# DLRM forward pass: embedding lookups, pairwise dot products, top network

A Trainium2 kernel in raw Bass, and a series of changes to it. Each change is traced through the code, then its result is given.

The kernel turns 512 samples, in four tiles of 128, into scores. The lookups in 26 tables are split two ways: small "hot" tables are looked up by one-hot matmuls with the table split into `table_hi` and `table_lo`, and the other tables are gathered by indirect DMA and transposed through `turn_ps`; both fill `features_t`. For each piece of samples, `products` puts dot products into one half of `gram_ps`, the scalar and vector engines copy the four 32-partition quadrants into `pairs`, and `fold` merges the late columns. `layer1`, `layer1_relu`, `layer2` and `score` then run the top network through `layer1_ps`, `layer2_ps` and, for the last tile, freed PSUM regions. Each engine has its own program, and counted semaphores such as `gram_done`, `pairs_act`, `folded`, `layer1_out` and `layer2_biased` order them.

## The inputs

The reference program's inputs, by name, type and shape:

~~~text
r_dense_features: float32 [512, 128]
ids: int32 [512, 26]
tbl_0: float32 [1250, 128]
tbl_1: float32 [1000, 128]
tbl_2: float32 [1250, 128]
tbl_3: float32 [1250, 128]
tbl_4: float32 [12500, 128]
tbl_5: float32 [1250, 128]
tbl_6: float32 [125000, 128]
tbl_7: float32 [1000, 128]
tbl_8: float32 [12500, 128]
tbl_9: float32 [1250, 128]
tbl_10: float32 [1250, 128]
tbl_11: float32 [1250, 128]
tbl_12: float32 [12500, 128]
tbl_13: float32 [1000, 128]
tbl_14: float32 [12500, 128]
tbl_15: float32 [12500, 128]
tbl_16: float32 [1000, 128]
tbl_17: float32 [12500, 128]
tbl_18: float32 [1250, 128]
tbl_19: float32 [1000, 128]
tbl_20: float32 [1250, 128]
tbl_21: float32 [1000, 128]
tbl_22: float32 [12500, 128]
tbl_23: float32 [1000, 128]
tbl_24: float32 [1250, 128]
tbl_25: float32 [1000, 128]
W_top1: float32 [607, 512]
b_top1: float32 [512]
W_top2: float32 [512, 256]
b_top2: float32 [256]
W_top3: float32 [256, 1]
~~~

## The kernel

This version passes the check below.

~~~python
from contextlib import ExitStack
import numpy as np
import concourse.bass as bass
from concourse import mybir
F32 = mybir.dt.float32
F32R = mybir.dt.float32r
I32 = mybir.dt.int32
I16 = mybir.dt.int16
ALU = mybir.AluOpType
ACT = mybir.ActivationFunctionType
TABLES = 26
FEATURES = TABLES + 1
SLOTS = 32
COLUMNS = 14
PAIR_PARTS = 4
HOT_GROUPS = ((0,), (2, 3), (1, 7), (13, 16), (19, 21), (23, 25))
GROUP_PARTS = (10, 10, 8, 8, 8, 8)
HOT = tuple(i for group in HOT_GROUPS for i in group)
HOT_PARTS = tuple(parts for group, parts in zip(HOT_GROUPS, GROUP_PARTS) for i in group)
GATHERED = tuple(i for i in range(TABLES) if i not in HOT)
PIECE_PARTS = 4
def group_cuts(g):
    if g == 0:
        return ((0, 2), (2, 4), (6, 4))
    return tuple((c, min(PIECE_PARTS, GROUP_PARTS[g] - c)) for c in range(0, GROUP_PARTS[g], PIECE_PARTS))
PIECES_HOT = [(g, t, c, count) for g in range(len(HOT_GROUPS)) for c, count in group_cuts(g) for t in range(len(HOT_GROUPS[g]))]
PARTS = [(g, c) for g in range(len(HOT_GROUPS)) for c in range(GROUP_PARTS[g])]
UNIT, BLOCK = 32, 64
TOGETHER = 4
UNITS_PER_TILE = 4
GROUPS = 3
SINGLE = len(GATHERED) - GROUPS * TOGETHER
PASSES = 1 + UNITS_PER_TILE
GATHERS = SINGLE + UNITS_PER_TILE * GROUPS
TURN_BEHIND = {(1, 4): 0, (1, 9): 1, (2, 3): 2, (2, 7): 3, (3, 3): 4, (3, 7): 5, (4, 3): 6, (4, 7): 7, (5, 3): 8, (5, 7): 9}
LOW_BEHIND = ((0, 1), (0, 3), (0, 5), (0, 7), (0, 9), (1, 0), (1, 2), (1, 4), (1, 5), (1, 7), (1, 9), (2, 0), (2, 2), (2, 5), (2, 7), (3, 0), (3, 2), (3, 5), (3, 7), (4, 0), (4, 2), (4, 5), (4, 7), (5, 0), (5, 2))
WARM = (4, 3)
FEATURE_OF = (0, *(1 + i for i in HOT), *(1 + i for i in GATHERED))
def pair_places():
    for k in range(4):
        for g in range(SLOTS):
            for i in range(PAIR_PARTS):
                c = 4 * i + k
                if g >= FEATURES or c >= COLUMNS:
                    yield 32 * k + g, i, None, False
                elif c + 1 <= g <= c + 13:
                    yield 32 * k + g, i, (c, g), False
                elif c + COLUMNS < FEATURES and g != c + COLUMNS:
                    yield 32 * k + g, i, (min(g, c + COLUMNS), max(g, c + COLUMNS)), True
                else:
                    yield 32 * k + g, i, None, False
FREE_ROWS = ((27, 5, 0, 4), (59, 5, 0, 4), (91, 5, 0, 3), (64, 64, 3, 1), (123, 5, 0, 3))
def dense_places():
    return [(p, i) for row, rows, part, parts in FREE_ROWS for i in range(part, part + parts) for p in range(row, row + rows)]
PIECES = [(n * BLOCK, BLOCK) for n in range(8)]
def sample_order():
    return [first + (2 * h + a) * (size // 4) + q for first, size in PIECES for q in range(size // 4) for a in range(2) for h in range(2)]
def pieces_through(sample):
    return sum(first + count <= sample for first, count in PIECES)
def pass_of(u):
    return PASSES * (u // UNITS_PER_TILE) + 1 + u % UNITS_PER_TILE
def dlrm_program(nc, ids, gathered_tables, hot_ids, hot_tables, dense_t, dense_f, w_pairs, w_dense, w2, columns, last_rows, late_rows, y):
    dim, batch = dense_f.shape
    P = 128
    tiles, units, blocks = batch // P, batch // UNIT, batch // BLOCK
    tile_blocks, quads = P // BLOCK, BLOCK // 4
    hidden1, hidden2 = w_pairs.shape[2], w2.shape[1]
    n1, n2 = hidden1 // P, hidden2 // P
    n_hot, n_groups, n_pieces = len(HOT), len(HOT_GROUPS), len(PIECES_HOT)
    piece_ring, ids_ring, rows_ring, hot_ring = 8, 3, 9, 8
    passes = tiles * PASSES
    widest = max(GROUPS, SINGLE)
    assert hidden1 == 512 and 1 + n_hot + len(GATHERED) == FEATURES
    with ExitStack() as ctx:
        def sbuf(name, shape, dt=F32):
            return ctx.enter_context(nc.sbuf_tensor(name, shape, dt))
        def psum(name, shape):
            return ctx.enter_context(nc.psum_tensor(name, shape, F32))
        def sem(name):
            return ctx.enter_context(nc.semaphore(name))
        ids_sb = sbuf("ids_sb", [P, tiles + 1, GATHERS], I32)
        row_at = sbuf("row_at", [P, tiles, GATHERS], I32)
        rows = sbuf("rows", [P, rows_ring, widest, dim])
        dense_sb = sbuf("dense_sb", [P, batch])
        features_t = sbuf("features_t", [P, batch // 2, SLOTS, 2])
        pairs = sbuf("pairs", [P, 2, 2, PAIR_PARTS, P])
        late_sb = sbuf("late_sb", [P, PAIR_PARTS], I32)
        w_pairs_sb = sbuf("w_pairs_sb", [P, PAIR_PARTS, hidden1])
        w_dense_sb = sbuf("w_dense_sb", [P, 2, hidden1])
        w2_sb = sbuf("w2_sb", [P, n1, hidden2])
        b1_sb = sbuf("b1_sb", [P, n1])
        last_rows_sb = sbuf("last_rows_sb", [P, 2, hidden2])
        hidden1_t = sbuf("hidden1_t", [P, n1, P])
        biased2 = sbuf("biased2", [P, hidden2])
        weighed2 = sbuf("weighed2", [P, 2, hidden2])
        ones = sbuf("ones", [1, P])
        y_columns = sbuf("y_columns", [P, tiles])
        y_rows = sbuf("y_rows", [tiles, P])
        ident = sbuf("ident", [P, P])
        row_ids = sbuf("row_ids", [P, 2, max(GROUP_PARTS)])
        hot_ids_sb = sbuf("hot_ids_sb", [P, ids_ring, 2, batch], I16)
        table_sb = sbuf("table_sb", [P, piece_ring, PIECE_PARTS * dim])
        table_hi = sbuf("table_hi", [P, piece_ring, PIECE_PARTS * dim], F32R)
        table_lo = sbuf("table_lo", [P, piece_ring, PIECE_PARTS * dim], F32R)
        one_hot = sbuf("one_hot", [P, hot_ring, 2, batch], F32R)
        turn_ps = psum("turn_ps", [P, 2, 512])
        gram_ps = psum("gram_ps", [P, 2, quads, 2 * SLOTS])
        layer1_ps = psum("layer1_ps", [P, 512])
        layer2_ps = psum("layer2_ps", [P, 512])
        first_ids_in, ids_in, dense_in, rows_found = sem("first_ids_in"), sem("ids_in"), sem("dense_in"), sem("rows_found")
        hot_ids_in = [sem(f"hot_ids_in{g}") for g in range(n_groups)]
        piece_in = [sem(f"piece_in{q}") for q in range(n_pieces)]
        weights_in, pair_weights_in, dense_weights_in = sem("weights_in"), sem("pair_weights_in"), sem("dense_weights_in")
        w_summed, w_joined = sem("w_summed"), sem("w_joined")
        slots_zeroed, pairs_zeroed = sem("slots_zeroed"), sem("pairs_zeroed")
        ones_made = sem("ones_made")
        ident_zeroed, ident_made, row_ids_made = sem("ident_zeroed"), sem("ident_made"), sem("row_ids_made")
        hi_made, hi_banked, lo_made, one_hot_made = sem("hi_made"), sem("hi_banked"), sem("lo_made"), sem("one_hot_made")
        part_used, hot_placed, last_placed = sem("part_used"), sem("hot_placed"), sem("last_placed")
        dense_joined = [sem(f"dense_joined{t}") for t in range(tiles)]
        rows_in = [sem(f"rows_in{p}") for p in range(passes)]
        last_rows_in = sem("last_rows_in")
        turned, placed = sem("turned"), sem("placed")
        dense_placed = sem("dense_placed")
        gram_done, pairs_act, pairs_dve, folded = sem("gram_done"), sem("pairs_act"), sem("pairs_dve"), sem("folded")
        layer1_done, layer1_out = sem("layer1_done"), sem("layer1_out")
        layer2_done, layer2_biased = sem("layer2_done"), sem("layer2_biased")
        y_out, y_turned, y_copied, y_stored = sem("y_out"), sem("y_turned"), sem("y_copied"), sem("y_stored")
        n_other_loads = 4
        n_w_runs = sum(d == 0 or dense_places()[d - 1] != (p - 1, i) for d, (p, i) in enumerate(dense_places()[:dim]))
        first_gathered = 1 + n_hot
        def samples_of(p):
            t, h = p // PASSES, p % PASSES - 1
            return (t * P, P) if h < 0 else (t * P + h * UNIT, UNIT)
        def gathers_of(p):
            return SINGLE if p % PASSES == 0 else GROUPS
        def tables_of(p):
            return SINGLE if p % PASSES == 0 else GROUPS * TOGETHER
        def pass_columns(p):
            first, size = samples_of(p)
            at = first_gathered if size == P else first_gathered + SINGLE
            return features_t[:, first // 2:(first + size) // 2, at:at + tables_of(p), :]
        def turned_pass(p):
            first, size = samples_of(p)
            return turn_ps[:, p % 2, 0:tables_of(p) * size].rearrange("p (s b two) -> p b s two", two=2, b=size // 2)
        last_turned = turn_ps[:, passes % 2, 0:UNIT * TOGETHER]
        def pair_block(n, j, k):
            count = len(range(k, COLUMNS, 4))
            first, size = PIECES[n]
            nq = size // 4
            b = first % P + nq * j
            at = FEATURES * (j % 2)
            src = gram_ps[32 * j:32 * j + FEATURES, n % 2, 0:nq, at:at + 2 * COLUMNS].rearrange("p q (h c) -> p h c q", h=2)
            return pairs[32 * k:32 * k + FEATURES, first // P % 2, :, 0:count, b:b + nq], src[:, :, k:k + 4 * (count - 1) + 1:4, :]
        def quadrants_of_act(n):
            return (0, 1)
        def hot_bank(g, t):
            return gram_ps[:, g % 2, t * quads // 2:(t + 1) * quads // 2, :].rearrange("p q c -> p (q c)")
        hi_banks = [layer1_ps[:, :], layer2_ps[:, :]]
        def row_id(g, c):
            return row_ids[:, int(GROUP_PARTS[g] != GROUP_PARTS[-1]), c:c + 1]
        def tables_through(g):
            return sum(len(group) for group in HOT_GROUPS[:g + 1])
        def hot_table(g, t):
            return tables_through(g) - len(HOT_GROUPS[g]) + t
        def parts_through(g, c):
            return PARTS.index((g, c)) + 1
        def piece_uses(q):
            g, t, first, count = PIECES_HOT[q]
            return parts_through(g, first + count - 1)
        def pieces_of(g):
            return [q for q, piece in enumerate(PIECES_HOT) if piece[0] == g]
        def piece_columns(of, q, c=None):
            g, t, first, count = PIECES_HOT[q]
            span = slice(0, count * dim) if c is None else slice((c - first) * dim, (c - first + 1) * dim)
            return of[:, q % piece_ring, span]
        def piece_with(g, t, c):
            return [q for q, (pg, pt, first, count) in enumerate(PIECES_HOT) if (pg, pt) == (g, t) and first <= c < first + count][0]
        def one_hot_at(g, c):
            return one_hot[:, PARTS.index((g, c)) % hot_ring, :, :]
        layer1_at = [layer1_ps[:, m * P:(m + 1) * P] for m in range(n1)]
        last_layer2_at = gram_ps[:, 0, 0:hidden2 // (2 * SLOTS), :].rearrange("p q c -> p (q c)")
        layer2_at = [layer2_ps[:, t % 2 * hidden2:(t % 2 + 1) * hidden2] for t in range(tiles - 1)] + [last_layer2_at]
        spare = gram_ps[:, 0, quads // 2:quads // 2 + 2, :].rearrange("p q c -> p (q c)")
        last_layer1_at = [layer1_ps[:, 0:P], turn_ps[:, 0, 0:P], turn_ps[:, 1, 0:P], spare]
        y_rows_at = layer1_ps[0:tiles, P:2 * P]
        def piece_in_memory(q):
            g, t, first, count = PIECES_HOT[q]
            at = (sum(HOT_PARTS[:hot_table(g, t)]) + first) * dim
            return hot_tables[:, at:at + count * dim]
        with nc.Block() as block:
            @block.sync
            def _(sp):
                def load_hot_ids(g):
                    first, size = hot_table(g, 0), len(HOT_GROUPS[g])
                    if g >= ids_ring:
                        sp.wait_ge(one_hot_made, parts_through(g - ids_ring, GROUP_PARTS[g - ids_ring] - 1))
                    sp.dma_start(hot_ids_sb[:, g % ids_ring, 0:size, :], hot_ids[:, first:first + size, :]).then_inc(hot_ids_in[g], 16)
                def load_piece(q):
                    if q >= piece_ring:
                        sp.wait_ge(lo_made, q - piece_ring + 1)
                    sp.dma_start(piece_columns(table_sb, q), piece_in_memory(q)).then_inc(piece_in[q], 16)
                sp.dma_start(ids_sb[:, 0:2, :], ids[:, 0:2, :]).then_inc(first_ids_in, 16)
                for q in pieces_of(0):
                    load_piece(q)
                for g in range(1, n_groups):
                    load_hot_ids(g)
                    for q in pieces_of(g):
                        load_piece(q)
                    if g == 1:
                        sp.dma_start(ids_sb[:, 2:, :], ids[:, 2:, :]).then_inc(ids_in, 16)
                    if g == 3:
                        sp.dma_start(w_dense_sb[:, :, :], w_dense).then_inc(dense_weights_in, 16)
                        sp.dma_start(dense_sb[:, :], dense_f).then_inc(dense_in, 16)
                        sp.dma_start(w_pairs_sb[:, :, :], w_pairs).then_inc(pair_weights_in, 16)
                sp.dma_start(w2_sb[:, :, :], w2.rearrange("(c p) n -> p c n", p=P)).then_inc(weights_in, 16)
                sp.dma_start(last_rows_sb[:, :, :], last_rows.broadcast_to([P, 2, hidden2])).then_inc(weights_in, 16)
                sp.dma_start(b1_sb[:, :], columns).then_inc(weights_in, 16)
                sp.dma_start(late_sb[:, :], late_rows).then_inc(weights_in, 16)
                def join_dense(t):
                    at = 0
                    for row, rows_, part, parts in FREE_ROWS:
                        sp.dma_start(pairs[row:row + rows_, t % 2, 0, part:part + parts, :],
                                     dense_t[at:at + rows_ * parts, t * P:(t + 1) * P].rearrange("(i r) b -> r i b", i=parts)
                                     ).then_inc(dense_joined[t], 16)
                        at += rows_ * parts
                sp.wait_ge(w_summed, 1)
                sp.wait_ge(pair_weights_in, 16)
                for d, (p, i) in enumerate(dense_places()[:dim]):
                    if d == 0 or dense_places()[d - 1] != (p - 1, i):
                        run = 1
                        while d + run < dim and dense_places()[d + run] == (p + run, i):
                            run += 1
                        sp.dma_start(w_pairs_sb[p:p + run, i, :], w_dense_sb[d:d + run, 0, :]).then_inc(w_joined, 16)
                sp.wait_ge(pairs_zeroed, 1)
                join_dense(0)
                join_dense(1)
                for t in range(tiles - 2):
                    sp.wait_ge(layer1_done, (t + 1) * n1)
                    join_dense(t + 2)
                sp.wait_ge(y_copied, 1)
                sp.dma_start(y.rearrange("(t p) o -> t (p o)", p=P), y_rows[:, :]).then_inc(y_stored, 16)
                sp.wait_ge(y_stored, 16)
            @block.gpsimd
            def _(pool):
                nc.gpsimd.memset(ident[:, :], 0.0).then_inc(ident_zeroed, 1)
                for kind, parts in enumerate((GROUP_PARTS[-1], max(GROUP_PARTS))):
                    nc.gpsimd.iota(row_ids[:, kind, 0:parts], pattern=[[1, parts]], base=0, channel_multiplier=parts,
                                   allow_small_or_imprecise_dtypes=True).then_inc(row_ids_made, 1)
                pool.wait_ge(ident_zeroed, 1)
                nc.gpsimd.affine_select(out=ident[:, :], in_=ident[:, :], compare_op=ALU.not_equal, fill=1.0,
                                        base=0, pattern=[[-1, P]], channel_multiplier=1).then_inc(ident_made, 1)
                nc.gpsimd.memset(features_t[:, batch // 4:, FEATURES:SLOTS, :], 0.0).then_inc(slots_zeroed, 1)
                nc.gpsimd.memset(pairs[:, :, 1, :, :], 0.0).then_inc(pairs_zeroed, 1)
                for t in range(tiles):
                    pool.wait_ge(rows_found, 1 + min(t, 1))
                    for h in range(PASSES):
                        p = PASSES * t + h
                        if p >= rows_ring:
                            pool.wait_ge(turned, p - rows_ring + 1)
                        for m in range(gathers_of(p)):
                            at = m if h == 0 else SINGLE + (h - 1) * GROUPS + m
                            pool.indirect_dma_start(rows[:, p % rows_ring, m, :], None, gathered_tables,
                                                    bass.IndirectOffsetOnAxis(ap=row_at[:, t, at:at + 1], axis=0)
                                                    ).then_inc(last_rows_in if t == tiles - 1 and at == GATHERS - 1
                                                               else rows_in[p], 16)
            @block.scalar
            def _(act):
                act.dma_start(hot_ids_sb[:, 0, 0:1, :], hot_ids[:, 0:1, :]).then_inc(hot_ids_in[0], 16)
                def place_pass(p):
                    act.wait_ge(turned, p + 1)
                    act.copy(pass_columns(p), turned_pass(p)).then_inc(placed, 1)
                def place_last_pass():
                    p, most = passes - 1, TOGETHER * (GROUPS - 1)
                    act.wait_ge(turned, p + 1)
                    act.copy(pass_columns(p)[:, :, 0:most, :], turned_pass(p)[:, :, 0:most, :]).then_inc(placed, 1)
                    act.wait_ge(turned, p + 2)
                    act.copy(pass_columns(p)[:, :, most:, :], last_turned.rearrange("p (s b two) -> p b s two", two=2, s=TOGETHER)).then_inc(placed, 1)
                def split(these):
                    for q in these:
                        act.wait_ge(piece_in[q], 16)
                        if q >= piece_ring:
                            act.wait_ge(part_used, piece_uses(q - piece_ring))
                        nc.scalar.activation(piece_columns(table_hi, q), piece_columns(table_sb, q), ACT.Copy).then_inc(hi_made, 1)
                    for q in these:
                        if q >= 2:
                            act.wait_ge(lo_made, q - 1)
                        act.wait_ge(hi_made, q + 1)
                        nc.scalar.activation(hi_banks[q % 2][:, 0:PIECES_HOT[q][3] * dim], piece_columns(table_hi, q).bitcast(F32),
                                             ACT.Copy).then_inc(hi_banked, 1)
                def place_hot(g):
                    act.wait_ge(part_used, parts_through(g, GROUP_PARTS[g] - 1))
                    for first, end in ((0, BLOCK), (BLOCK, batch)) if g == n_groups - 1 else ((0, batch),):
                        for t in range(1 if g == n_groups - 1 else len(HOT_GROUPS[g])):
                            act.copy(features_t[:, first // 2:end // 2, 1 + hot_table(g, t), :],
                                     hot_bank(g, t)[:, first:end].rearrange("p (b two) -> p b two", two=2)).then_inc(hot_placed, 1)
                turn_in = {place: p for place, p in TURN_BEHIND.items()}
                for q in pieces_of(0):
                    split([q])
                split(pieces_of(1)[0:2])
                split(pieces_of(1)[2:4])
                place_hot(0)
                split(pieces_of(1)[4:])
                split(pieces_of(2)[:2])
                place_pass(turn_in[1, 4])
                split(pieces_of(2)[2:])
                place_pass(turn_in[1, 9])
                split(pieces_of(3)[:2])
                for g in range(2, n_groups):
                    place_hot(g - 1)
                    if g + 1 < n_groups:
                        split(pieces_of(g + 1)[2:])
                    if (g, 3) in turn_in:
                        place_pass(turn_in[g, 3])
                    if g + 2 < n_groups:
                        split(pieces_of(g + 2)[:2])
                    if g == n_groups - 1:
                        place_hot(g)
                    place_pass(turn_in[g, 7])
                def pairs_of_act(n, quadrants=(0, 1)):
                    act.wait_ge(gram_done, n + 1)
                    for j in quadrants:
                        for k in range(4):
                            last = act.copy(*pair_block(n, j, k))
                    if j == quadrants_of_act(n)[-1]:
                        last.then_inc(pairs_act, 1)
                def layer1_relu(t, at):
                    if t >= 1:
                        act.wait_ge(layer2_done, t)
                    for m in range(n1):
                        if t < tiles - 1:
                            act.wait_ge(layer1_done, (t + 1) * n1)
                        else:
                            act.wait_ge(layer1_done, t * n1 + m + 1)
                        nc.scalar.activation(hidden1_t[:, m, :], at[m], ACT.Relu, bias=b1_sb[:, m:m + 1]).then_inc(layer1_out, 1)
                act.wait_ge(weights_in, 16 * n_other_loads)
                act.wait_ge(pairs_zeroed, 1)
                pairs_of_act(0)
                pairs_of_act(1)
                place_pass(PASSES * 2)
                place_pass(pass_of(8))
                pairs_of_act(2)
                place_pass(pass_of(9))
                pairs_of_act(3)
                layer1_relu(0, layer1_at)
                place_pass(pass_of(10))
                pairs_of_act(4)
                place_pass(pass_of(11))
                layer1_relu(1, layer1_at)
                place_pass(PASSES * 3)
                pairs_of_act(5, (0,))
                place_pass(pass_of(12))
                place_pass(pass_of(13))
                pairs_of_act(5, (1,))
                pairs_of_act(6, (0,))
                place_pass(pass_of(14))
                pairs_of_act(6, (1,))
                place_last_pass()
                layer1_relu(2, layer1_at)
                pairs_of_act(7)
                layer1_relu(tiles - 1, last_layer1_at)
                act.wait_ge(y_turned, 1)
                act.copy(y_rows[:, :], y_rows_at).then_inc(y_copied, 1)
            @block.vector
            def _(dve):
                nc.vector.memset(features_t[:, 0:batch // 4, FEATURES:SLOTS, :], 0.0).then_inc(slots_zeroed, 1)
                nc.vector.memset(ones[:, :], 1.0).then_inc(ones_made, 1)
                dve.wait_ge(first_ids_in, 16)
                nc.vector.tensor_tensor(row_at[:, 0, :], ids_sb[:, 1, :], ids_sb[:, 0, :], ALU.add).then_inc(rows_found, 1)
                dve.wait_ge(row_ids_made, 2)
                def find_other_rows():
                    dve.wait_ge(ids_in, 16)
                    starts = ids_sb[:, 0:1, :].broadcast_to([P, tiles - 1, GATHERS])
                    nc.vector.tensor_tensor(row_at[:, 1:, :], ids_sb[:, 2:, :], starts, ALU.add).then_inc(rows_found, 1)
                def low_part(q):
                    dve.wait_ge(hi_banked, q + 1)
                    if q >= piece_ring:
                        dve.wait_ge(part_used, piece_uses(q - piece_ring))
                    nc.vector.tensor_tensor(piece_columns(table_lo, q), piece_columns(table_sb, q),
                                            hi_banks[q % 2][:, 0:PIECES_HOT[q][3] * dim], ALU.subtract).then_inc(lo_made, 1)
                def one_hot_part(g, c):
                    size = len(HOT_GROUPS[g])
                    if c == 0:
                        dve.wait_ge(hot_ids_in[g], 16)
                    if parts_through(g, c) > hot_ring:
                        dve.wait_ge(part_used, parts_through(g, c) - hot_ring)
                    nc.vector.tensor_scalar(one_hot_at(g, c)[:, 0:size, :], hot_ids_sb[:, g % ids_ring, 0:size, :], row_id(g, c),
                                            None, ALU.is_equal).then_inc(one_hot_made, 1)
                def sum_dense_weights():
                    dve.wait_ge(dense_weights_in, 16)
                    nc.vector.tensor_tensor(w_dense_sb[:, 0, :], w_dense_sb[:, 0, :], w_dense_sb[:, 1, :], ALU.add).then_inc(w_summed, 1)
                for g in range(n_groups):
                    for c in range(GROUP_PARTS[g]):
                        one_hot_part(g, c)
                        if (g, c) in LOW_BEHIND:
                            low_part(LOW_BEHIND.index((g, c)))
                        if (g, c) == (1, 8):
                            find_other_rows()
                        if (g, c) == (4, 1):
                            sum_dense_weights()
                dve.wait_ge(dense_in, 16)
                nc.vector.tensor_copy(features_t[:, :, 0, :], dense_sb[:, :].rearrange("p (b two) -> p b two", two=2)).then_inc(dense_placed, 1)
                dve.wait_ge(part_used, len(PARTS))
                for first, end in ((0, BLOCK), (BLOCK, batch)):
                    nc.vector.tensor_copy(features_t[:, first // 2:end // 2, n_hot, :],
                                          hot_bank(n_groups - 1, 1)[:, first:end].rearrange("p (b two) -> p b two", two=2)).then_inc(last_placed, 1)
                def pairs_of_dve(n):
                    dve.wait_ge(gram_done, n + 1)
                    for j in [j for j in range(4) if j not in quadrants_of_act(n)]:
                        for k in range(4):
                            last = nc.vector.tensor_copy(*pair_block(n, j, k))
                    last.then_inc(pairs_dve, 1)
                def fold(n):
                    dve.wait_ge(pairs_act, n + 1)
                    dve.wait_ge(pairs_dve, n + 1)
                    first, size = PIECES[n]
                    dve.wait_ge(dense_joined[first // P], 16 * len(FREE_ROWS))
                    b = first % P
                    both = pairs[:, first // P % 2, :, :, b:b + size]
                    late = late_sb[:, :].rearrange("p (i o) -> p i o", o=1).broadcast_to([P, PAIR_PARTS, size])
                    nc.vector.copy_predicated(both[:, 0], late, both[:, 1]).then_inc(folded, 1)
                def score(t):
                    dve.wait_ge(layer2_done, t + 1)
                    biased = layer2_at[t]
                    if t < tiles - 1:
                        nc.vector.tensor_tensor(biased2[:, :], layer2_at[t], last_rows_sb[:, 0, :], ALU.add).then_inc(layer2_biased, 1)
                        dve.wait_ge(layer2_biased, t + 1)
                        biased = biased2[:, :]
                    nc.vector.scalar_tensor_tensor(weighed2[:, t % 2, :], biased, 0.0, last_rows_sb[:, 1, :], ALU.max, ALU.mult,
                                                   accum_out=y_columns[:, t:t + 1]).then_inc(y_out, 1)
                dve.wait_ge(weights_in, 16 * n_other_loads)
                dve.wait_ge(pairs_zeroed, 1)
                pairs_of_dve(0)
                pairs_of_dve(1)
                fold(0)
                fold(1)
                pairs_of_dve(2)
                fold(2)
                pairs_of_dve(3)
                fold(3)
                pairs_of_dve(4)
                fold(4)
                score(0)
                pairs_of_dve(5)
                fold(5)
                score(1)
                pairs_of_dve(6)
                fold(6)
                pairs_of_dve(7)
                fold(7)
                score(2)
                score(3)
            @block.tensor
            def _(pe):
                def turn_pass(p):
                    if p >= 2:
                        pe.wait_ge(placed, p - 1)
                    pe.wait_ge(rows_in[p], 16 * gathers_of(p))
                    for m in range(gathers_of(p)):
                        last = nc.tensor.transpose(turn_ps[:, p % 2, m * P:(m + 1) * P], rows[:, p % rows_ring, m, :], ident[:, :])
                    last.then_inc(turned, 1)
                def turn_last_pass():
                    p = passes - 1
                    pe.wait_ge(placed, p - 1)
                    pe.wait_ge(rows_in[p], 16 * (GROUPS - 1))
                    for m in range(GROUPS - 1):
                        last = nc.tensor.transpose(turn_ps[:, p % 2, m * P:(m + 1) * P], rows[:, p % rows_ring, m, :], ident[:, :])
                    last.then_inc(turned, 1)
                    pe.wait_ge(placed, p)
                    pe.wait_ge(last_rows_in, 16)
                    nc.tensor.transpose(last_turned, rows[:, p % rows_ring, GROUPS - 1, :], ident[:, :]).then_inc(turned, 1)
                def products(n):
                    first, size = PIECES[n]
                    if n < 2:
                        pe.wait_ge(slots_zeroed, 2)
                        pe.wait_ge(dense_placed, 1)
                        pe.wait_ge(hot_placed, n_hot - 1 + n)
                        pe.wait_ge(last_placed, 1 + n)
                    pe.wait_ge(placed, pass_of((first + size) // UNIT - 1) + 1 + (first + size == batch))
                    if n >= 2:
                        pe.wait_ge(pairs_act, n - 1)
                        pe.wait_ge(pairs_dve, n - 1)
                    for q in range(size // 4):
                        for h in range(2):
                            two = first // 2 + 2 * q
                            last = nc.tensor.matmul(gram_ps[64 * h:64 * h + SLOTS + FEATURES, n % 2, q, 0:2 * FEATURES],
                                                    features_t[:, two:two + 2, :, h].rearrange("p a s -> p (a s)")[:, 0:SLOTS + FEATURES],
                                                    features_t[:, two:two + 2, 0:FEATURES, h], start=True, stop=True)
                    last.then_inc(gram_done, 1)
                def layer1_pairs(t, m, at):
                    pe.wait_ge(folded, pieces_through((t + 1) * P))
                    for i in range(PAIR_PARTS):
                        last = nc.tensor.matmul(at[m], w_pairs_sb[:, i, m * P:(m + 1) * P], pairs[:, t % 2, 0, i, :],
                                                start=(i == 0), stop=(i == PAIR_PARTS - 1))
                    last.then_inc(layer1_done, 1)
                def layer1(t, parts):
                    if t >= 1:
                        pe.wait_ge(layer1_out, t * n1)
                    for m in parts:
                        layer1_pairs(t, m, layer1_at)
                def layer2(t):
                    if 1 <= t < tiles - 1:
                        pe.wait_ge(layer2_biased, t)
                    for i in range(n1):
                        if t == tiles - 1:
                            pe.wait_ge(layer1_out, t * n1 + i + 1)
                        elif i == 0:
                            pe.wait_ge(layer1_out, (t + 1) * n1)
                        last = nc.tensor.matmul(layer2_at[t], hidden1_t[:, i, :], w2_sb[:, i, :],
                                                start=(i == 0 and t < tiles - 1), stop=(i == n1 - 1))
                    last.then_inc(layer2_done, 1)
                def last_bias():
                    pe.wait_ge(pairs_act, len(PIECES) - 1)
                    pe.wait_ge(pairs_dve, len(PIECES) - 1)
                    pe.wait_ge(weights_in, 16 * n_other_loads)
                    pe.wait_ge(ones_made, 1)
                    nc.tensor.matmul(last_layer2_at, ones[:, :], last_rows_sb[0:1, 0, :], start=True, stop=False)
                pe.wait_ge(ident_made, 1)
                for copies in WARM:
                    idents = ident[:, :].rearrange("p (o c) -> p o c", o=1).broadcast_to([P, copies, P])
                    nc.tensor.matmul(turn_ps[:, 1, 0:copies * P], ident[:, :], idents, start=True, stop=True)
                for g, c in PARTS:
                    if c == 0 and g >= 2:
                        pe.wait_ge(hot_placed, tables_through(g - 2))
                    pe.wait_ge(one_hot_made, parts_through(g, c))
                    for t in range(len(HOT_GROUPS[g])):
                        q = piece_with(g, t, c)
                        if c == PIECES_HOT[q][2]:
                            pe.wait_ge(hi_made, q + 1)
                            pe.wait_ge(lo_made, q + 1)
                        nc.tensor.matmul(hot_bank(g, t), piece_columns(table_hi, q, c), one_hot_at(g, c)[:, t, :],
                                         start=(c == 0), stop=False)
                        last = nc.tensor.matmul(hot_bank(g, t), piece_columns(table_lo, q, c), one_hot_at(g, c)[:, t, :],
                                                start=False, stop=(c == GROUP_PARTS[g] - 1))
                    last.then_inc(part_used, 1)
                    if (g, c) in TURN_BEHIND:
                        turn_pass(TURN_BEHIND[g, c])
                products(0)
                products(1)
                turn_pass(PASSES * 2)
                turn_pass(pass_of(8))
                products(2)
                turn_pass(pass_of(9))
                products(3)
                pe.wait_ge(w_joined, 16 * n_w_runs)
                layer1(0, (0, 1, 2, 3))
                turn_pass(pass_of(10))
                products(4)
                layer2(0)
                turn_pass(pass_of(11))
                layer1(1, (0, 1, 2, 3))
                turn_pass(PASSES * 3)
                products(5)
                turn_pass(pass_of(12))
                turn_pass(pass_of(13))
                layer2(1)
                products(6)
                turn_pass(pass_of(14))
                layer1(2, (0, 1))
                turn_last_pass()
                layer1(2, (2, 3))
                products(7)
                layer2(2)
                last_bias()
                for m in range(n1):
                    layer1_pairs(tiles - 1, m, last_layer1_at)
                layer2(tiles - 1)
                pe.wait_ge(y_out, tiles)
                nc.tensor.transpose(y_rows_at, y_columns[:, :], ident[:, :]).then_inc(y_turned, 1)
def kernel(**inputs):
    import numpy as _np
    import concourse.bacc as _bacc
    from concourse import mybir as _mybir
    from concourse.bass_utils import run_bass_kernel_spmd as _run
    nc = _bacc.Bacc("TRN2", target_bir_lowering=False, num_devices=1)
    arrays = {}
    def give(name, a):
        a = _np.ascontiguousarray(a)
        arrays[f"in_{name}"] = a
        return nc.dram_tensor(f"in_{name}", a.shape, _mybir.dt.from_np(a.dtype), kind="ExternalInput").ap()
    w1 = _np.asarray(inputs["W_top1"])
    dim = inputs["r_dense_features"].shape[1]
    pair_row = {}
    for a in range(FEATURES):
        for b in range(a + 1, FEATURES):
            pair_row[a, b] = dim + len(pair_row)
    w_pairs = _np.zeros((128, PAIR_PARTS, w1.shape[1]), w1.dtype)
    late_rows = _np.zeros((128, PAIR_PARTS), _np.int32)
    for p, i, pair, late in pair_places():
        late_rows[p, i] = late
        if pair is not None:
            w_pairs[p, i] = w1[pair_row[tuple(sorted(FEATURE_OF[s] for s in pair))]]
    w_dense = _np.stack([w1[:dim], w1[dim + len(pair_row):]], axis=1)
    dense = _np.asarray(inputs["r_dense_features"])
    dense_t = _np.zeros((len(dense_places()), dense.shape[0]), dense.dtype)
    dense_t[:dim] = dense.T
    order = sample_order()
    columns = _np.asarray(inputs["b_top1"]).reshape(-1, 128).T
    last_rows = _np.stack([_np.asarray(inputs[n]).reshape(-1) for n in ("b_top2", "W_top3")])[None]
    tables = [_np.asarray(inputs[f"tbl_{i}"]) for i in range(TABLES)]
    ids = _np.asarray(inputs["ids"])[order]
    single = ids[:, list(GATHERED[:SINGLE])].reshape(-1, 128, SINGLE).transpose(1, 0, 2)
    by_unit = ids[:, list(GATHERED[SINGLE:])].reshape(-1, UNITS_PER_TILE, UNIT, GROUPS, TOGETHER)
    by_unit = by_unit.transpose(4, 2, 0, 1, 3).reshape(128, -1, UNITS_PER_TILE * GROUPS)
    starts = _np.cumsum([0] + [tables[i].shape[0] for i in GATHERED])[:-1].astype(_np.int32)
    single_starts = _np.tile(starts[None, :SINGLE], (128, 1))
    unit_starts = _np.tile(_np.repeat(starts[SINGLE:].reshape(GROUPS, TOGETHER).T, UNIT, axis=0), UNITS_PER_TILE)
    table_starts = _np.concatenate([single_starts, unit_starts], axis=1).astype(_np.int32)
    low_halves = _np.ascontiguousarray(ids.T[list(HOT)]).view(_np.int16)[:, ::2]
    hot_tables = []
    for i, parts in zip(HOT, HOT_PARTS):
        padded = _np.zeros((128 * parts, dim), w1.dtype)
        padded[:tables[i].shape[0]] = tables[i]
        hot_tables.append(padded.reshape(128, parts * dim))
    args = [
        give("ids", _np.concatenate([table_starts[:, None], _np.concatenate([single, by_unit], axis=2)], axis=1)),
        give("gathered_tables", _np.concatenate([tables[i] for i in GATHERED])),
        give("hot_ids", _np.broadcast_to(low_halves, (128, *low_halves.shape))),
        give("hot_tables", _np.concatenate(hot_tables, axis=1)),
        give("dense_t", dense_t),
        give("dense_f", dense[order].T),
        give("w_pairs", w_pairs),
        give("w_dense", w_dense),
        give("w2", inputs["W_top2"]),
        give("columns", columns),
        give("last_rows", last_rows),
        give("late_rows", late_rows),
    ]
    y = nc.dram_tensor("y", (inputs["ids"].shape[0], 1), _mybir.dt.float32, kind="ExternalOutput").ap()
    dlrm_program(nc, *args, y)
    r = _run(nc, [arrays], core_ids=[0])
    return r.results[0]["y"]
~~~

## The check

Each version is built for the chip and then run in the instruction-level simulator with its race detector on. The run must end, and the outputs must be finite and agree with the reference within bounds. A version can fail by a data race (a PSUM bank conflict among them), a semaphore race, a deadlock, NaN or inf, wrong values, a read of memory that it has not written, or a refusal by the build. The simulator fills memory that was never written with NaN and refuses most reads of bytes that still belong to an earlier tile.

## Change 1, to the kernel above

~~~diff
--- before.py
+++ after.py
@@ -499,7 +499,7 @@
                     for m in parts:
                         layer1_pairs(t, m, layer1_at)
                 def layer2(t):
-                    if 1 <= t < tiles - 1:
+                    if t >= 1:
                         pe.wait_ge(layer2_biased, t)
                     for i in range(n1):
                         if t == tiles - 1:
~~~

The change makes `layer2` wait on `layer2_biased` for every `t` from 1 on, the last tile included. Two things are to be checked: whether `score` raises `layer2_biased` to `tiles - 1` without needing anything the tensor engine issues after that wait, and whether the bias that `last_bias` puts in `last_layer2_at` stays there, with its written-bits set, until `layer2(tiles - 1)` adds to it.

`PIECES` covers 512 samples, so `tiles` is 4, and the changed line adds one wait: `layer2_biased` at 3 inside `layer2(3)`. `score` raises it under `if t < tiles - 1`, once each for t = 0, 1 and 2. `score(2)` stands behind `fold(7)` and waits for `layer2_done` at 3, which `layer2(2)` raises. `fold(7)` needs the copies of piece 7, and those need `products(7)` and, through `layer1_relu(2)`, `layer1(2, (2, 3))`. The tensor engine issues all of these ahead of the new wait, so the count reaches 3.

`last_bias` writes `gram_ps[:, 0]` from quad 0 with `start=True`. Four `layer1_pairs` sums follow, into `layer1_ps`, `turn_ps[:, 0]`, `turn_ps[:, 1]` and `spare`. `spare` begins at quad 8, which is 8 × 64 = 512 fp32 words further on, in the next bank. The Trainium skill, page "PSUM — Partial Sum Buffer", states that a starting matmul clears written-bits only in the 2 KiB bank of its output. The bias keeps its bits, and `layer2(3)`, whose `start` is False, adds to it.

Verdict: it passes the check.

Result: the version passed the check.

## Change 2, on top of change 1

~~~diff
--- before.py
+++ after.py
@@ -52,7 +52,10 @@
 FREE_ROWS = ((27, 5, 0, 4), (59, 5, 0, 4), (91, 5, 0, 3), (64, 64, 3, 1), (123, 5, 0, 3))
 def dense_places():
     return [(p, i) for row, rows, part, parts in FREE_ROWS for i in range(part, part + parts) for p in range(row, row + rows)]
-PIECES = [(n * BLOCK, BLOCK) for n in range(8)]
+def pieces():
+    whole = [(n * BLOCK, BLOCK) for n in range(7)]
+    return whole + [(7 * BLOCK, UNIT), (7 * BLOCK + UNIT, UNIT)]
+PIECES = pieces()
 def sample_order():
     return [first + (2 * h + a) * (size // 4) + q for first, size in PIECES for q in range(size // 4) for a in range(2) for h in range(2)]
 def pieces_through(sample):
@@ -153,7 +156,7 @@
             src = gram_ps[32 * j:32 * j + FEATURES, n % 2, 0:nq, at:at + 2 * COLUMNS].rearrange("p q (h c) -> p h c q", h=2)
             return pairs[32 * k:32 * k + FEATURES, first // P % 2, :, 0:count, b:b + nq], src[:, :, k:k + 4 * (count - 1) + 1:4, :]
         def quadrants_of_act(n):
-            return (0, 1)
+            return (0,) if n == 7 else (0, 1)
         def hot_bank(g, t):
             return gram_ps[:, g % 2, t * quads // 2:(t + 1) * quads // 2, :].rearrange("p q c -> p (q c)")
         hi_banks = [layer1_ps[:, :], layer2_ps[:, :]]
@@ -179,9 +182,8 @@
         def one_hot_at(g, c):
             return one_hot[:, PARTS.index((g, c)) % hot_ring, :, :]
         layer1_at = [layer1_ps[:, m * P:(m + 1) * P] for m in range(n1)]
-        last_layer2_at = gram_ps[:, 0, 0:hidden2 // (2 * SLOTS), :].rearrange("p q c -> p (q c)")
-        layer2_at = [layer2_ps[:, t % 2 * hidden2:(t % 2 + 1) * hidden2] for t in range(tiles - 1)] + [last_layer2_at]
-        spare = gram_ps[:, 0, quads // 2:quads // 2 + 2, :].rearrange("p q c -> p (q c)")
+        layer2_at = [layer2_ps[:, h * hidden2:(h + 1) * hidden2] for h in range(2)]
+        spare = gram_ps[:, 1, quads // 2:quads // 2 + 2, :].rearrange("p q c -> p (q c)")
         last_layer1_at = [layer1_ps[:, 0:P], turn_ps[:, 0, 0:P], turn_ps[:, 1, 0:P], spare]
         y_rows_at = layer1_ps[0:tiles, P:2 * P]
         def piece_in_memory(q):
@@ -343,21 +345,21 @@
                 place_pass(pass_of(9))
                 pairs_of_act(3)
                 layer1_relu(0, layer1_at)
+                pairs_of_act(4)
                 place_pass(pass_of(10))
-                pairs_of_act(4)
                 place_pass(pass_of(11))
                 layer1_relu(1, layer1_at)
                 place_pass(PASSES * 3)
-                pairs_of_act(5, (0,))
+                pairs_of_act(5)
                 place_pass(pass_of(12))
                 place_pass(pass_of(13))
-                pairs_of_act(5, (1,))
                 pairs_of_act(6, (0,))
                 place_pass(pass_of(14))
                 pairs_of_act(6, (1,))
                 place_last_pass()
                 layer1_relu(2, layer1_at)
-                pairs_of_act(7)
+                pairs_of_act(7, (0,))
+                pairs_of_act(8)
                 layer1_relu(tiles - 1, last_layer1_at)
                 act.wait_ge(y_turned, 1)
                 act.copy(y_rows[:, :], y_rows_at).then_inc(y_copied, 1)
@@ -365,6 +367,7 @@
             def _(dve):
                 nc.vector.memset(features_t[:, 0:batch // 4, FEATURES:SLOTS, :], 0.0).then_inc(slots_zeroed, 1)
                 nc.vector.memset(ones[:, :], 1.0).then_inc(ones_made, 1)
+                nc.vector.memset(pairs[:, 0, 1, :, :], 0.0).then_inc(pairs_zeroed, 1)
                 dve.wait_ge(first_ids_in, 16)
                 nc.vector.tensor_tensor(row_at[:, 0, :], ids_sb[:, 1, :], ids_sb[:, 0, :], ALU.add).then_inc(rows_found, 1)
                 dve.wait_ge(row_ids_made, 2)
@@ -421,9 +424,9 @@
                     nc.vector.copy_predicated(both[:, 0], late, both[:, 1]).then_inc(folded, 1)
                 def score(t):
                     dve.wait_ge(layer2_done, t + 1)
-                    biased = layer2_at[t]
+                    biased = layer2_at[t % 2]
                     if t < tiles - 1:
-                        nc.vector.tensor_tensor(biased2[:, :], layer2_at[t], last_rows_sb[:, 0, :], ALU.add).then_inc(layer2_biased, 1)
+                        nc.vector.tensor_tensor(biased2[:, :], layer2_at[t % 2], last_rows_sb[:, 0, :], ALU.add).then_inc(layer2_biased, 1)
                         dve.wait_ge(layer2_biased, t + 1)
                         biased = biased2[:, :]
                     nc.vector.scalar_tensor_tensor(weighed2[:, t % 2, :], biased, 0.0, last_rows_sb[:, 1, :], ALU.max, ALU.mult,
@@ -445,9 +448,11 @@
                 fold(5)
                 score(1)
                 pairs_of_dve(6)
+                pairs_of_dve(7)
                 fold(6)
-                pairs_of_dve(7)
                 fold(7)
+                pairs_of_dve(8)
+                fold(8)
                 score(2)
                 score(3)
             @block.tensor
@@ -506,15 +511,14 @@
                             pe.wait_ge(layer1_out, t * n1 + i + 1)
                         elif i == 0:
                             pe.wait_ge(layer1_out, (t + 1) * n1)
-                        last = nc.tensor.matmul(layer2_at[t], hidden1_t[:, i, :], w2_sb[:, i, :],
+                        last = nc.tensor.matmul(layer2_at[t % 2], hidden1_t[:, i, :], w2_sb[:, i, :],
                                                 start=(i == 0 and t < tiles - 1), stop=(i == n1 - 1))
                     last.then_inc(layer2_done, 1)
                 def last_bias():
-                    pe.wait_ge(pairs_act, len(PIECES) - 1)
-                    pe.wait_ge(pairs_dve, len(PIECES) - 1)
+                    pe.wait_ge(layer2_biased, tiles - 1)
                     pe.wait_ge(weights_in, 16 * n_other_loads)
                     pe.wait_ge(ones_made, 1)
-                    nc.tensor.matmul(last_layer2_at, ones[:, :], last_rows_sb[0:1, 0, :], start=True, stop=False)
+                    nc.tensor.matmul(layer2_at[(tiles - 1) % 2], ones[:, :], last_rows_sb[0:1, 0, :], start=True, stop=False)
                 pe.wait_ge(ident_made, 1)
                 for copies in WARM:
                     idents = ident[:, :].rearrange("p (o c) -> p o c", o=1).broadcast_to([P, copies, P])
@@ -556,14 +560,16 @@
                 layer2(1)
                 products(6)
                 turn_pass(pass_of(14))
-                layer1(2, (0, 1))
+                layer1(2, (0,))
+                products(7)
+                layer1(2, (1, 2))
                 turn_last_pass()
-                layer1(2, (2, 3))
-                products(7)
+                layer1(2, (3,))
+                products(8)
                 layer2(2)
-                last_bias()
                 for m in range(n1):
                     layer1_pairs(tiles - 1, m, last_layer1_at)
+                last_bias()
                 layer2(tiles - 1)
                 pe.wait_ge(y_out, tiles)
                 nc.tensor.transpose(y_rows_at, y_columns[:, :], ident[:, :]).then_inc(y_turned, 1)
~~~

The change splits the last piece in two, moves the last layer-2 sum to `layer2_ps` and `spare` to `gram_ps[:, 1]`, reorders engine work, and adds a vector memset of `pairs[:, 0, 1]`. Two things are to be checked: whether `last_bias` starts only after `score(2)` has read `layer2_ps`, and whether waits for `pairs_zeroed` at 1 and the writers of `pairs[:, 0, 1]` remain ordered.

`last_bias` now opens with `pe.wait_ge(layer2_biased, tiles - 1)`, a wait for 3. The third increment sits on the `tensor_tensor` of `score(2)`, the only instruction there that reads `layer2_ps`; the next one reads `biased2`. `score(2)` needs `layer2(2)`, issued ahead of `last_bias`. The bias therefore lands after the read.

The vector engine's third memset writes `pairs[:, 0, 1, :, :]`. Pool still issues `nc.gpsimd.memset(pairs[:, :, 1, :, :], 0.0)`, whose range contains those same 512 words per partition. The only wait ahead of it is `pool.wait_ge(ident_zeroed, 1)`, on Pool's own first memset, and the vector program has no wait before its memset. Two engines write the same bytes with nothing between them.

Both store zero, so this overlap alone would not harm a chip. The count is a second fault: `pairs_zeroed` ends at 2 while its waits ask for 1, so the vector increment alone can meet the wait ahead of `pairs_of_act(0)`. Those copies come later, so the unordered memsets of `pairs` are met first, as a data race.

Verdict: it fails with a data race.

Result: the version failed with a data race.

~~~text
RaceCondition: Single-core race (core 0)
WRITE(pairs) without proper synchronization with prior op WRITE(pairs) which is DVE instruction #3, but this WRITE is only synchronized with DVE instructions through #0.
Prior Instruction I-682 : DVE Memset out=[dt.float32@pairs_set+512:[[2048, 128], [1, 512]]] mode=Const constant=0  update:S[pairs_zeroed]++1
Current Instruction I-163 :  PL Memset out=[dt.float32@pairs_set+512:[[2048, 128], [1024, 2], [1, 512]]] mode=Const constant=0  update:S[pairs_zeroed]++1
~~~

## Change 3, on top of change 1

~~~diff
--- before.py
+++ after.py
@@ -52,7 +52,10 @@
 FREE_ROWS = ((27, 5, 0, 4), (59, 5, 0, 4), (91, 5, 0, 3), (64, 64, 3, 1), (123, 5, 0, 3))
 def dense_places():
     return [(p, i) for row, rows, part, parts in FREE_ROWS for i in range(part, part + parts) for p in range(row, row + rows)]
-PIECES = [(n * BLOCK, BLOCK) for n in range(8)]
+def pieces():
+    whole = [(n * BLOCK, BLOCK) for n in range(7)]
+    return whole + [(7 * BLOCK, UNIT), (7 * BLOCK + UNIT, UNIT)]
+PIECES = pieces()
 def sample_order():
     return [first + (2 * h + a) * (size // 4) + q for first, size in PIECES for q in range(size // 4) for a in range(2) for h in range(2)]
 def pieces_through(sample):
@@ -153,7 +156,7 @@
             src = gram_ps[32 * j:32 * j + FEATURES, n % 2, 0:nq, at:at + 2 * COLUMNS].rearrange("p q (h c) -> p h c q", h=2)
             return pairs[32 * k:32 * k + FEATURES, first // P % 2, :, 0:count, b:b + nq], src[:, :, k:k + 4 * (count - 1) + 1:4, :]
         def quadrants_of_act(n):
-            return (0, 1)
+            return (0,) if n == 7 else (0, 1)
         def hot_bank(g, t):
             return gram_ps[:, g % 2, t * quads // 2:(t + 1) * quads // 2, :].rearrange("p q c -> p (q c)")
         hi_banks = [layer1_ps[:, :], layer2_ps[:, :]]
@@ -179,9 +182,8 @@
         def one_hot_at(g, c):
             return one_hot[:, PARTS.index((g, c)) % hot_ring, :, :]
         layer1_at = [layer1_ps[:, m * P:(m + 1) * P] for m in range(n1)]
-        last_layer2_at = gram_ps[:, 0, 0:hidden2 // (2 * SLOTS), :].rearrange("p q c -> p (q c)")
-        layer2_at = [layer2_ps[:, t % 2 * hidden2:(t % 2 + 1) * hidden2] for t in range(tiles - 1)] + [last_layer2_at]
-        spare = gram_ps[:, 0, quads // 2:quads // 2 + 2, :].rearrange("p q c -> p (q c)")
+        layer2_at = [layer2_ps[:, h * hidden2:(h + 1) * hidden2] for h in range(2)]
+        spare = gram_ps[:, 1, quads // 2:quads // 2 + 2, :].rearrange("p q c -> p (q c)")
         last_layer1_at = [layer1_ps[:, 0:P], turn_ps[:, 0, 0:P], turn_ps[:, 1, 0:P], spare]
         y_rows_at = layer1_ps[0:tiles, P:2 * P]
         def piece_in_memory(q):
@@ -355,9 +357,10 @@
                 pairs_of_act(6, (0,))
                 place_pass(pass_of(14))
                 pairs_of_act(6, (1,))
+                pairs_of_act(7, (0,))
                 place_last_pass()
                 layer1_relu(2, layer1_at)
-                pairs_of_act(7)
+                pairs_of_act(8)
                 layer1_relu(tiles - 1, last_layer1_at)
                 act.wait_ge(y_turned, 1)
                 act.copy(y_rows[:, :], y_rows_at).then_inc(y_copied, 1)
@@ -421,9 +424,9 @@
                     nc.vector.copy_predicated(both[:, 0], late, both[:, 1]).then_inc(folded, 1)
                 def score(t):
                     dve.wait_ge(layer2_done, t + 1)
-                    biased = layer2_at[t]
+                    biased = layer2_at[t % 2]
                     if t < tiles - 1:
-                        nc.vector.tensor_tensor(biased2[:, :], layer2_at[t], last_rows_sb[:, 0, :], ALU.add).then_inc(layer2_biased, 1)
+                        nc.vector.tensor_tensor(biased2[:, :], layer2_at[t % 2], last_rows_sb[:, 0, :], ALU.add).then_inc(layer2_biased, 1)
                         dve.wait_ge(layer2_biased, t + 1)
                         biased = biased2[:, :]
                     nc.vector.scalar_tensor_tensor(weighed2[:, t % 2, :], biased, 0.0, last_rows_sb[:, 1, :], ALU.max, ALU.mult,
@@ -445,9 +448,11 @@
                 fold(5)
                 score(1)
                 pairs_of_dve(6)
+                pairs_of_dve(7)
                 fold(6)
-                pairs_of_dve(7)
                 fold(7)
+                pairs_of_dve(8)
+                fold(8)
                 score(2)
                 score(3)
             @block.tensor
@@ -506,15 +511,14 @@
                             pe.wait_ge(layer1_out, t * n1 + i + 1)
                         elif i == 0:
                             pe.wait_ge(layer1_out, (t + 1) * n1)
-                        last = nc.tensor.matmul(layer2_at[t], hidden1_t[:, i, :], w2_sb[:, i, :],
+                        last = nc.tensor.matmul(layer2_at[t % 2], hidden1_t[:, i, :], w2_sb[:, i, :],
                                                 start=(i == 0 and t < tiles - 1), stop=(i == n1 - 1))
                     last.then_inc(layer2_done, 1)
                 def last_bias():
-                    pe.wait_ge(pairs_act, len(PIECES) - 1)
-                    pe.wait_ge(pairs_dve, len(PIECES) - 1)
+                    pe.wait_ge(layer2_biased, tiles - 1)
                     pe.wait_ge(weights_in, 16 * n_other_loads)
                     pe.wait_ge(ones_made, 1)
-                    nc.tensor.matmul(last_layer2_at, ones[:, :], last_rows_sb[0:1, 0, :], start=True, stop=False)
+                    nc.tensor.matmul(layer2_at[(tiles - 1) % 2], ones[:, :], last_rows_sb[0:1, 0, :], start=True, stop=False)
                 pe.wait_ge(ident_made, 1)
                 for copies in WARM:
                     idents = ident[:, :].rearrange("p (o c) -> p o c", o=1).broadcast_to([P, copies, P])
@@ -556,14 +560,16 @@
                 layer2(1)
                 products(6)
                 turn_pass(pass_of(14))
-                layer1(2, (0, 1))
+                layer1(2, (0,))
+                products(7)
+                layer1(2, (1, 2))
                 turn_last_pass()
-                layer1(2, (2, 3))
-                products(7)
+                layer1(2, (3,))
+                products(8)
                 layer2(2)
-                last_bias()
                 for m in range(n1):
                     layer1_pairs(tiles - 1, m, last_layer1_at)
+                last_bias()
                 layer2(tiles - 1)
                 pe.wait_ge(y_out, tiles)
                 nc.tensor.transpose(y_rows_at, y_columns[:, :], ident[:, :]).then_inc(y_turned, 1)
~~~

The change splits the last 64-sample piece into two of 32, moves the last layer-2 sum into `layer2_ps` and `spare` into `gram_ps[:, 1]`, and reorders the closing work. Two things are to be checked: whether `pairs_of_act(7, (0,))`, ahead of `place_last_pass`, waits only on products the tensor engine can reach, and whether `last_bias` writes `layer2_ps` only after `score(2)` has read it.

`pairs_of_act(7, (0,))` waits for `gram_done` at 8, raised by `products(7)`, which stands ahead of `turn_last_pass()`. Piece 7 is now samples 448 to 479, so `products(7)` asks `placed` for `pass_of(14) + 1` = 19; `place_pass(pass_of(14))`, earlier on the scalar queue, gives the nineteenth. It asks `pairs_act` and `pairs_dve` for 6, given by piece 5. `layer1(2, (0,))` before it needs `folded` at 6 and `layer1_out` at 8, from `fold(5)` and `layer1_relu(1)`. None needs the last pass. Quadrant 0 goes to the scalar engine and 1, 2, 3 to the vector engine, and j = 0 matches the test that raises `pairs_act`.

`last_bias` waits for `layer2_biased` at 3, raised by the `tensor_tensor` of `score(2)` that reads `layer2_at[0]`; afterwards `score(2)` reads only SBUF. That score needs `fold(8)` and `layer2(2)`, hence `products(8)`, all reachable before `last_bias`. `spare`, quads 8 and 9 of `gram_ps[:, 1]`, last held piece 5, and `layer1_pairs` waits for `folded` at 9. The bias and `layer2(3)` share `layer2_at[1]`.

Verdict: it passes the check.

Result: the version passed the check.

## Change 4, to the kernel above

~~~diff
--- before.py
+++ after.py
@@ -153,7 +153,7 @@
             src = gram_ps[32 * j:32 * j + FEATURES, n % 2, 0:nq, at:at + 2 * COLUMNS].rearrange("p q (h c) -> p h c q", h=2)
             return pairs[32 * k:32 * k + FEATURES, first // P % 2, :, 0:count, b:b + nq], src[:, :, k:k + 4 * (count - 1) + 1:4, :]
         def quadrants_of_act(n):
-            return (0, 1)
+            return (0,) if n == 7 else (0, 1)
         def hot_bank(g, t):
             return gram_ps[:, g % 2, t * quads // 2:(t + 1) * quads // 2, :].rearrange("p q c -> p (q c)")
         hi_banks = [layer1_ps[:, :], layer2_ps[:, :]]
~~~

The change makes `quadrants_of_act` return `(0,)` for piece 7 and `(0, 1)` for every other piece. Two things are to be checked: whether each quadrant of piece 7 is copied into `pairs` by exactly one of `pairs_of_act` and `pairs_of_dve`, and whether `pairs_of_act(7)` still raises `pairs_act` to the count for which `fold(7)` waits.

`pairs_of_act(n, quadrants=(0, 1))` loops over its argument, not over `quadrants_of_act(n)`, and the scalar program calls `pairs_of_act(7)` with the default. It therefore copies quadrants 0 and 1. `pairs_of_dve(7)` takes every j outside `quadrants_of_act(7)`, now `(0,)`, so it copies 1, 2 and 3. Quadrant 1 is copied twice, from `gram_ps[32:59, 1]`. Each engine first waits for `gram_done` at 8, and no wait orders one engine's copies against the other's. The Trainium skill, page "PSUM — Partial Sum Buffer", states that two engines on one bank and 32-partition quadrant at once collide, reads against reads included. The scalar and vector reads of `gram_ps` are an unordered bank conflict, a data race that a chip suffers too.

For the count, j is 1 when the scalar loop ends, and `if j == quadrants_of_act(n)[-1]` compares it with 0. Piece 7 raises nothing, `pairs_act` stays at 7, and `fold(7)` waits for 8 without end. That second fault comes after the vector engine's piece-7 copies, so the colliding reads are met first.

Verdict: it fails with a data race.

Result: the version failed with a data race.

~~~text
PsumBankConflict: PSUM bank conflict (core 0): Activation READ(gram_ps) and the earlier DVE READ(gram_ps) both use PSUM bank 4, partitions 32-63, and nothing orders them: the earlier instruction is DVE instruction #156 and engine Activation is only synchronized with DVE instructions through #141. Two engines may not access one 2048-byte PSUM bank within the same 32-partition quadrant at the same time, reads included and whether or not their bytes overlap (here partitions 32-58 on DVE and 32-58 on Activation): the bank is one single-ported RAM per partition and the hardware does not arbitrate. On trn2 the NEFF runs to completion and NRT reports TRAINIUM_NC_ERROR_TYPE_PSUM_COLLISION (NRT_EXEC_COMPLETED_WITH_ERR, code 1004), a colliding read can return corrupted data and a colliding Activation or DVE write is mostly dropped; measured for every pairing of a PE write, an Activation read or write and a DVE read or write in one block, clean across quadrants and across banks. Order the two with a semaphore wait, or put them on different banks. (neuron-cc's scheduler fences such pairs, in a pass concourse does not run; Tile serializes the accesses to each PSUM bank.)
[cut]
~~~

## Change 5, on top of change 3

~~~diff
--- before.py
+++ after.py
@@ -182,8 +182,9 @@
         def one_hot_at(g, c):
             return one_hot[:, PARTS.index((g, c)) % hot_ring, :, :]
         layer1_at = [layer1_ps[:, m * P:(m + 1) * P] for m in range(n1)]
-        layer2_at = [layer2_ps[:, h * hidden2:(h + 1) * hidden2] for h in range(2)]
-        spare = gram_ps[:, 1, quads // 2:quads // 2 + 2, :].rearrange("p q c -> p (q c)")
+        last_layer2_at = gram_ps[:, 0, 0:hidden2 // (2 * SLOTS), :].rearrange("p q c -> p (q c)")
+        layer2_at = [layer2_ps[:, t % 2 * hidden2:(t % 2 + 1) * hidden2] for t in range(tiles - 1)] + [last_layer2_at]
+        spare = gram_ps[:, 0, quads // 2:quads // 2 + 2, :].rearrange("p q c -> p (q c)")
         last_layer1_at = [layer1_ps[:, 0:P], turn_ps[:, 0, 0:P], turn_ps[:, 1, 0:P], spare]
         y_rows_at = layer1_ps[0:tiles, P:2 * P]
         def piece_in_memory(q):
~~~

The change restores `last_layer2_at` and the four-entry `layer2_at` list and puts `spare` back in `gram_ps[:, 0]`, leaving the code that indexes `layer2_at` as it is. Two things are to be checked: whether `last_bias`, `layer2` and `score` use the same region for the last tile, and whether `spare` holds no product still to be read when `layer1_pairs` writes it.

`layer2_at` has four entries again: `layer2_ps` first half, second half, first half, then `last_layer2_at`. The users still index by parity. `layer2` and `score` take `layer2_at[t % 2]`, and `last_bias` takes `layer2_at[(tiles - 1) % 2]`. With `tiles` at 4, the last tile is entry 1 in all three, the second half of `layer2_ps`. Entries 2 and 3 are never used. `last_bias` waits for `layer2_biased` at 3, so `score(2)` has read entry 0 before the starting matmul touches that bank, and `layer2(3)` adds to the bias.

`spare` is quads 8 and 9 of `gram_ps[:, 0]`. Piece 6, with 64 samples, filled quads 0 to 15 of that half; piece 8, with 32, fills quads 0 to 7. `layer1_pairs(3, 3, ...)` first waits for `folded` at 9. `fold(6)` and `fold(8)` each wait for `pairs_act` and `pairs_dve` past their own piece, 7 and 9, so every copy out of this half has ended. The starting matmul into `spare` therefore overwrites only products already read.

Verdict: it passes the check.

Result: the version passed the check.
